# A change to a kernel

A Trainium2 kernel in raw Bass. Each change is traced through the code before it is run; then its result is given, and at the end why.

## The inputs

From the reference program:

~~~python
kernel_name = 'mk_conv_seq_d2_conv_nchw256_r2_6fe9de'
~~~

The reference program's inputs, by name, type and shape:

~~~text
x: float32 [8, 128, 32, 32]
L0_conv_norm_w: float32 [128]
L0_conv_norm_b: float32 [128]
L0_conv_wq: float32 [128, 128]
L0_conv_bq: float32 [128]
L0_conv_wk: float32 [128, 128]
L0_conv_bk: float32 [128]
L0_conv_wv: float32 [128, 128]
L0_conv_bv: float32 [128]
L0_conv_wp: float32 [128, 128]
L0_conv_bp: float32 [128]
L1_conv_w1: float32 [49, 32]
L1_conv_b1: float32 [32]
L1_conv_w2: float32 [32, 3]
L1_conv_b2: float32 [3]
L1_conv_wr: float32 [128, 128]
~~~

## The kernel

This version passes the check below. Parts that the changes do not touch are left out, as marked.

~~~python
from contextlib import ExitStack
import numpy as np
import concourse.bass as bass
from concourse import mybir
F32 = mybir.dt.float32
F32R = mybir.dt.float32r
ALU = mybir.AluOpType
ACT = mybir.ActivationFunctionType
AX = mybir.AxisListType
B, C, SIDE = 8, 128, 32
N = SIDE * SIDE
P = 128
HALF = 512
TILES = N // P
GROUPS = 16
GN_EPS = 1e-6
SCALE = float(C) ** -0.5
TAPS = 7
NK = TAPS * TAPS
KEPS = 1e-8
NZ = 7
CH = 16 * NZ
NF = (NK + 1) // 2
UA = 2 * CH + 2 * NF
UB = 4 * NZ
UR = UA + TILES * UB
UW = TILES * UA + UB
HID = 32
T_U1, T_U2, T_PR, T_EX, T_COS = 0, HALF, 2 * HALF, 2 * HALF + 2 * P, 2 * HALF + 2 * P + 2 * CH
T_END = T_COS + N
M_EYE, M_AVG, M_MASK, M_SEL = 0, P, 2 * P, 2 * P + 16
M_XY = M_SEL + NF
M_ONES = M_XY + 2
M_MEAN = M_ONES + NK
M_TR = M_MEAN + 1
M_END = M_TR + NK
ML_P2, ML_P = 0, 1
ML_ABS, ML_BIG = 3, 5
ML_TINY, ML_RB = 6, 7
ML_S, ML_A = 8, 10
ML_SQ, ML_N2, ML_NR = 12, 14, 15
ML_M, ML_D = 16, 17
ML_GE = 18
ML_SC, ML_SGN = 20, 22
ML_NN, ML_RN = 23, 24
ML_UV = 25
ML_LAM, ML_L2 = 27, 28
ML_E, ML_K, ML_RS = 29, 30, 31
ML_END = 32
GAM = 2 * NZ * CH
def shape_tables():
    h = np.arange(SIDE)
    z = np.stack([f(2 * np.pi * u * h / SIDE) for u in (13, 14, 15) for f in (np.cos, np.sin)]
                 + [np.cos(np.pi * h)], 1)
    z /= np.linalg.norm(z, axis=0)
    u = np.arange(-SIDE // 2, SIDE // 2)
    dft = np.exp(-2j * np.pi * np.outer(u, h) / SIDE) / np.sqrt(SIDE)
    r = TAPS // 2
    d = np.stack([np.exp(-2j * np.pi * a * h / SIDE) for a in range(-r, r + 1)])
    o = []
    for a in range(-r, r + 1):
        wrapped = np.zeros((SIDE, SIDE))
        for row in range(SIDE):
            if not 0 <= row + a < SIDE:
                wrapped[row, (row + a) % SIDE] = 1
        o.append(z.T @ (dft.conj().T @ wrapped @ dft) @ z)
    o = np.stack(o)
    taps = [(a, b) for a in range(TAPS) for b in range(TAPS)]
    ana = np.zeros((P, UW))
    centre = taps[:NF]
    for t in range(TILES):
        for hl in range(4):
            hh = 4 * t + hl
            for w in range(SIDE):
                row = hl * SIDE + w
                ana[row, t * UA + w * NZ:t * UA + (w + 1) * NZ] = z[hh]
                ph = np.array([2 * np.pi * ((a - r) * hh + (b - r) * w) / SIDE for a, b in centre])
                ana[row, t * UA + 2 * CH:t * UA + 2 * CH + NF] = np.cos(ph) / SIDE
                ana[row, t * UA + 2 * CH + NF:(t + 1) * UA] = -np.sin(ph) / SIDE
    for hl in range(4):
        for w in range(SIDE):
            ana[hl * SIDE + w, TILES * UA + hl * NZ:TILES * UA + (hl + 1) * NZ] = z[w]
    syn = np.zeros((P, T_END))
    for w in range(16):
        for q in range(NZ):
            syn[w * NZ + q, T_U1 + w:T_U1 + HALF:16] = -z[:, q]
            syn[w * NZ + q, T_U2 + w * SIDE:T_U2 + (w + 1) * SIDE] = -z[:, q]
    for c in range(2):
        for hl in range(16):
            for a in range(NZ):
                for q in range(NZ):
                    v = z[16 * c + hl, a]
                    syn[hl * NZ + q, T_PR + c * P + a * NZ + q] = v
                    syn[a * NZ + q, T_EX + c * CH + hl * NZ + q] = -v
    syn[:NK, T_COS:T_COS + N] = np.stack([np.outer(d[a], d[b]).real.ravel() for a, b in taps])
    g1 = np.stack([np.einsum("rs,w->swr", o[a], d[b]).real.reshape(NZ, -1) for a, b in taps])
    gam = g1.reshape(NK, NZ, 2, CH).transpose(0, 2, 1, 3).reshape(NK, -1)
    gam3 = np.stack([np.kron(o[a], o[b]).real for a, b in taps]).reshape(NK, -1)
    misc = np.zeros((P, M_END))
    misc[:, M_EYE:M_EYE + P] = np.eye(P)
    misc[:, M_AVG:M_AVG + P] = np.kron(np.eye(GROUPS), np.full((C // GROUPS,) * 2, GROUPS / C))
    for row in range(CH):
        misc[row, M_MASK + row // NZ] = 1
    for i, (a, b) in enumerate(taps):
        misc[i, M_SEL + min(i, NK - 1 - i)] = 1
        misc[i, M_XY:M_XY + 2] = (b - r, a - r)
        misc[b * TAPS + a, M_TR + i] = 1
    misc[:, M_ONES:M_ONES + NK] = 1
    misc[:, M_MEAN] = 1.0 / C
    f = np.float32
    return {"ana": ana.astype(f), "syn": syn.astype(f), "gam": gam.astype(f),
            "gam3": gam3.astype(f), "misc": misc.astype(f)}
def attention_filter_kernel(nc, x, norm_w, norm_b, wq, bq, wk, bk, wv, bv, wp, bp, w1, b1, w2, b2,
                            wr, ana, syn, gam, gam3, misc, out):
    x_v = x.rearrange("b c h w -> b c (h w)")
    out_v = out.rearrange("b c h w -> c b (h w)")
    with ExitStack() as ctx:
        def sb(name, shape, dt=F32):
            return ctx.enter_context(nc.sbuf_tensor(name, shape, dt))
        def sem(name):
            return ctx.enter_context(nc.semaphore(name))
        X = sb("X", [P, B * N])
        T = sb("T", [P, N])
        HNH, HNL = sb("HNH", [P, N], F32R), sb("HNL", [P, N], F32R)
        QH, QL = sb("QH", [P, N], F32R), sb("QL", [P, N], F32R)
        KH, KL = sb("KH", [P, N], F32R), sb("KL", [P, N], F32R)
        VH, VL = sb("VH", [P, TILES, P], F32R), sb("VL", [P, TILES, P], F32R)
        E = sb("E", [P, 4 * N])
        ETH = sb("ETH", [P, 2 * TILES * HALF], F32R)
        ETL = sb("ETL", [P, 2 * TILES * HALF], F32R)
        XTH, XTL = sb("XTH", [P, TILES, P], F32R), sb("XTL", [P, TILES, P], F32R)
        R = sb("R", [P, B * UR])
        ANH, ANL = sb("ANH", [P, UW], F32R), sb("ANL", [P, UW], F32R)
        SYN = sb("SYN", [P, T_END])
        MISC = sb("MISC", [P, M_END])
        WRAW = E[:, 0:5 * P].rearrange("p (i c) -> p i c", i=5)
        WT = E[:, 5 * P:9 * P].rearrange("p (i c) -> p i c", i=4)
        WPT = E[:, 9 * P:10 * P]
        WH, WL = sb("WH", [P, 4, P], F32R), sb("WL", [P, 4, P], F32R)
        VEC = sb("VEC", [P, 6])
        BQS, BVP = sb("BQS", [P, 1]), sb("BVP", [P, 1])
        STAT = sb("STAT", [P, 12])
        MV = sb("MV", [P, 2])
        GM, GD, GS = sb("GM", [P, 1]), sb("GD", [P, 1]), sb("GS", [P, 1])
        GA, GB = sb("GA", [P, 1]), sb("GB", [P, 1])
        MINUS_HALF, ONE = sb("MINUS_HALF", [P, 1]), sb("ONE", [P, 1])
        UNUSED = sb("UNUSED", [P, 1])
        NMX, RS, RI = sb("NMX", [P, 2]), sb("RS", [P, 4]), sb("RI", [P, 4])
        W1, B1, W2 = sb("W1", [NK, HID]), sb("B1", [HID, 1]), sb("W2", [HID, 3])
        W2R, B2 = sb("W2R", [HID, 3, NK]), sb("B2", [NK, 3])
        C25, W1S, HIDV = sb("C25", [NF, B]), sb("W1S", [NF, HID]), sb("HIDV", [HID, B])
        ML = sb("ML", [NK, ML_END, B])
        FR = R[:, :].rearrange("p (b u) -> p b u", b=B)[:, :, 2 * CH:2 * CH + 2 * NF]
        K = sb("K", [NK, 2 * B])
        G3S = sb("G3S", [NK, P])
        PS = ctx.enter_context(nc.psum_tensor("PS", [P, 8 * HALF], F32))
        eye = MISC[:, M_EYE:M_EYE + P]
        avg = MISC[:, M_AVG:M_AVG + P]
        QI, KI, VI, RI_ = 0, 1, 2, 3
        def s_bank(t):
            return PS[:, (t % 2) * N:(t % 2 + 1) * N]
        def bank(i, n=HALF, parts=P):
            return PS[0:parts, i * HALF:i * HALF + n]
        ET_BANK, PV_BANK, MISC_BANK = 4, 6, 7
        GN1_AT, GN2_AT, W1S_AT = 256, 288, 320
        LAST_PV_BANK, LAST_U_BANK = 0, 1
        MIX_BANK = (7, 5)
        at = [0]
        def carve(n):
            a = at[0]
            at[0] += n
            return ETH[:, a:a + n], ETL[:, a:a + n]
        SYH, SYL = carve(T_END)
        RTH, RTL = carve(4 * P)
        V3H, V3L = carve(P)
        VTH, VTL = carve(4 * P)
        GH, GL = carve(4 * CH)
        ZH, ZL = carve(N)
        KBH, KBL = carve(P)
        GAMS, GAM3S = E[0:NK, 0:GAM], E[0:NK, GAM:GAM + NK * NK]
        KHAT, KX, ZF, GF = E[:, 0:N], E[:, N:2 * N], E[:, 2 * N:3 * N], E[:, 3 * N:3 * N + 4 * CH]
        RST = T[:, 0:4 * P]
        R3S = T[0:NK, 4 * P:5 * P]
        GC = T[0:CH, 5 * P:5 * P + B * 4 * NZ]
        G3C = E[0:NK, 3 * N + 4 * CH:3 * N + 4 * CH + B * NK]
        names = """
            d_x0 d_xs d_w d_w2 d_vec d_misc d_ana d_syn d_mlp d_gam d_out
            g_one p_wt v_wpt v_wt p_bvp v_bvp v_bqs a_wh v_wl a_ah g_al v_w2r p_w1s v_w1s a_root
            v_st p_gn1 p_gn2 v_gn g_gn v_t a_hh v_hl g_hl
            p_q a_qh v_ql p_k a_kh v_kl p_v a_vh v_vl
            p_s v_mx a_exp v_ri g_scl p_tr a_hi v_lo
            p_pv v_x1 g_x1 p_xt a_xh v_xl p_u a_ur
            v_m2 a_mag p_c25 v_c25 p_hid v_hid p_par v_ml v_n2 a_nr a_lam v_ex a_ex p_sum v_k p_kt
            p_g v_g a_sh v_syl
            g_rst p_rt a_rth v_rtl p_r3 a_r3 v_g3s p_v3 a_v3h v_v3l v_gf a_gh v_gl p_vt a_vth v_vtl
            a_kbh v_kbl p_kh a_kh2 g_kx p_z v_z a_zh g_zl p_o v_o""".split()
        s = {n: sem(n) for n in names}
        block = ctx.enter_context(nc.Block())
        def passes(hi1, lo1, hi2, lo2):
            return ((hi1, hi2), (hi1, lo2), (lo1, hi2))
        def attention(run, eng):
            run(0, True, False, True)
            with eng.Fori(1, B - 1) as b:
                run(b, True, True, True)
            run(B - 1, True, True, False)
            run(B, False, True, False)
        def synthesis(first, step, eng):
            first()
            step(0, 3)
            with eng.Fori(1, B - 3) as i:
                step(i, 3)
            for i in range(B - 3, B):
                step(i, B - 1 - i)
        def is_later(n):
            return not isinstance(n, int) or n > 0
        @block.sync
        def _(sp):
            sp.dma_start(MISC[:], misc).then_inc(s["d_misc"], 16)
            for i, w in ((0, wq), (1, wk), (4, wr)):
                sp.dma_start(WRAW[:, i, :], w).then_inc(s["d_w"], 16)
# ... lines 221 to 224 left out
            sp.dma_start(W2[:], w2).then_inc(s["d_mlp"], 16)
            sp.dma_start(B2[:], b2.rearrange("(a c) -> a c", a=1).broadcast_to([NK, 3]))\
                .then_inc(s["d_mlp"], 16)
            for b in range(1, B):
                sp.dma_start(X[:, b * N:(b + 1) * N], x_v[b]).then_inc(s["d_xs"], 16)
            sp.dma_start(SYN[:], syn).then_inc(s["d_syn"], 16)
            sp.wait_ge(s["p_tr"], 2 * TILES * B)
            sp.dma_start(GAMS, gam).then_inc(s["d_gam"], 16)
# ... lines 233 to 239 left out
        def _(pe):
            def mm(o, a, b_, start, stop):
                return pe.matmul(o, a, b_, start=start, stop=stop)
            pe.wait_ge(s["d_misc"], 16)
            def group_norm_mean(n, bk_):
                pe.wait_ge(s["v_st"], 3 * n + 3)
                mm(bank(bk_)[:, GN1_AT:GN1_AT + 1], avg, MV[:, 0:1], True, True).then_inc(s["p_gn1"], 1)
            def group_norm_variance(n, bk_):
                pe.wait_ge(s["v_gn"], 8 * n + 3)
                mm(bank(bk_)[:, GN2_AT:GN2_AT + 1], avg, GD[:], True, True).then_inc(s["p_gn2"], 1)
            group_norm_mean(0, PV_BANK)
            pe.wait_ge(s["d_w"], 16 * 3)
# ... lines 252 to 259 left out
            mm(bank(PV_BANK)[:, 0:P], WRAW[:, 2, :], WPT, True, True)
            mm(bank(PV_BANK)[:, P:P + 1], WPT, VEC[:, 4:5], True, True).then_inc(s["p_bvp"], 1)
            def project(w, done, base):
                for h in range(2):
                    o = PS[:, base + h * HALF:base + (h + 1) * HALF]
                    for n, (a, r) in enumerate(passes(WH[:, w, :], WL[:, w, :],
                                                      HNH[:, h * HALF:(h + 1) * HALF],
                                                      HNL[:, h * HALF:(h + 1) * HALF])):
                        ins = mm(o, a, r, n == 0, n == 2)
                    ins.then_inc(s[done], 1)
            def scores(b, t):
                q0 = slice(t * P, (t + 1) * P)
                for n, (a, r) in enumerate(passes(QH[:, q0], QL[:, q0], KH, KL)):
                    for h in range(2):
                        ins = mm(s_bank(t)[:, h * HALF:(h + 1) * HALF], a,
                                 r[:, h * HALF:(h + 1) * HALF], n == 0, n == 2)
                ins.then_inc(s["p_s"], 1)
# ... lines 277 to 302 left out
            def x1_transposes(p, h):
                pe.wait_ge(s["v_x1"], 2 * p + h + 1)
                for j in range(4):
                    c0 = h * HALF + j * P
                    ins = pe.transpose(bank(MISC_BANK)[:, j * P:(j + 1) * P], T[:, c0:c0 + P], eye)
                ins.then_inc(s["p_xt"], 1)
            def project_v(b, h):
                for j in range(4):
                    t0 = (4 * h + j) * P
                    for n, (a, r) in enumerate(passes(HNH[:, t0:t0 + P], HNL[:, t0:t0 + P],
                                                      WH[:, VI, :], WL[:, VI, :])):
                        ins = mm(bank(MISC_BANK)[:, j * P:(j + 1) * P], a, r, n == 0, n == 2)
                ins.then_inc(s["p_v"], 1)
            def in_tile(t, o):
                rows = slice(TILES * UA, UW)
                for n, (a, r) in enumerate(passes(XTH[:, t, :], XTL[:, t, :],
                                                  ANH[:, rows], ANL[:, rows])):
                    ins = mm(o[:, UA + t * UB:UA + (t + 1) * UB], a, r, n == 0, n == 2)
                return ins
            def over_tiles(t, o):
                cols = slice(t * UA, (t + 1) * UA)
                for n, (a, r) in enumerate(passes(XTH[:, t, :], XTL[:, t, :],
                                                  ANH[:, cols], ANL[:, cols])):
                    mm(o[:, 0:UA], a, r, t == 0 and n == 0, t == TILES - 1 and n == 2)
# ... lines 327 to 336 left out
            def rt(n):
# ... lines 338 to 345 left out
                ins.then_inc(s["p_rt"], 1)
            def r3(n, after_mix=True):
                pe.wait_ge(s["v_rtl"], n + 1)
                pe.wait_ge(s["v_syl"], 1)
                if after_mix:
                    pe.wait_ge(s["v_o"], 2 * n - 2)
                m = 0
                for c in range(2):
                    w = slice(T_PR + c * P, T_PR + (c + 1) * P)
                    d_ = slice((2 + c) * P, (3 + c) * P)
                    for a, r in passes(SYH[0:CH, w], SYL[0:CH, w], RTH[0:CH, d_], RTL[0:CH, d_]):
                        ins = mm(bank(5)[:, 0:P], a, r, m == 0, m == 5)
                        m += 1
                ins.then_inc(s["p_r3"], 1)
            def v3(n):
                pe.wait_ge(s["a_r3"], n + 1)
                pe.wait_ge(s["v_g3s"], n + 1)
                mm(bank(5)[:, P:2 * P], G3S[:], R3S, True, True).then_inc(s["p_v3"], 1)
            def vt(n):
                pe.wait_ge(s["v_v3l"], n + 1)
                pe.wait_ge(s["v_gl"], n + 1)
                for i in range(4):
                    d_ = slice(i * P, (i + 1) * P)
                    g = slice(i * CH, (i + 1) * CH)
                    jobs = list(passes(GH[0:CH, g], GL[0:CH, g], RTH[0:CH, d_], RTL[0:CH, d_]))
                    if i >= 2:
                        w = slice(T_EX + (i - 2) * CH, T_EX + (i - 1) * CH)
                        jobs += passes(SYH[0:NK, w], SYL[0:NK, w], V3H[0:NK, :], V3L[0:NK, :])
                    for m, (a, r) in enumerate(jobs):
                        ins = mm(bank(6)[0:CH, d_], a, r, m == 0, m == len(jobs) - 1)
                ins.then_inc(s["p_vt"], 1)
            def khat(n, h):
                if h == 0:
                    pe.wait_ge(s["v_kbl"], n + 1)
                if is_later(n):
                    pe.wait_ge(s["a_kh2"], 2 * n + h - 1)
                w = slice(T_COS + h * HALF, T_COS + (h + 1) * HALF)
                for m, (a, r) in enumerate(passes(KBH[0:NK, :], KBL[0:NK, :],
                                                  SYH[0:NK, w], SYL[0:NK, w])):
                    ins = mm(bank(2 + h), a, r, m == 0, m == 2)
                ins.then_inc(s["p_kh"], 1)
            def z(b, h):
                pe.wait_ge(s["v_vtl"], b + 1)
                jobs = []
                d_ = slice((2 + h) * P, (3 + h) * P)
                for a, r in passes(VTH[0:CH, d_], VTL[0:CH, d_], SYH[0:CH, T_U2:T_U2 + HALF],
                                   SYL[0:CH, T_U2:T_U2 + HALF]):
                    jobs.append((bank(h), a, r))
                w = slice(T_U1 + h * 256, T_U1 + (h + 1) * 256)
                grid = bank(h).rearrange("c (h w) -> c h w", w=SIDE)
                for i in range(2):
                    d_ = slice(i * P, (i + 1) * P)
                    for a, r in passes(VTH[0:CH, d_], VTL[0:CH, d_], SYH[0:CH, w], SYL[0:CH, w]):
                        jobs.append((grid[:, :, 16 * i:16 * (i + 1)], a,
                                     r.rearrange("c (h w) -> c h w", w=16)))
                for m, (o, a, r) in enumerate(jobs):
                    ins = mm(o, a, r, m == 0, m == len(jobs) - 1)
                ins.then_inc(s["p_z"], 1)
            def mix(b, h):
                pe.wait_ge(s["g_zl"], 2 * b + h + 1)
                if is_later(b):
                    pe.wait_ge(s["v_o"], 2 * b + h - 1)
                d_ = slice(h * HALF, (h + 1) * HALF)
                for m, (a, r) in enumerate(passes(WH[:, RI_, :], WL[:, RI_, :], ZH[:, d_], ZL[:, d_])):
                    ins = mm(bank(MIX_BANK[h]), a, r, m == 0, m == 2)
                ins.then_inc(s["p_o"], 1)
            def image(b, cur, prev, nxt):
# ... lines 413 to 424 left out
                for t in range(TILES):
# ... lines 426 to 487 left out
                    if t == 6 and cur:
# ... lines 489 to 491 left out
                        else:
                            pe.wait_ge(s["d_mlp"], 16 * 4)
                            mm(bank(PV_BANK)[0:NF, W1S_AT:W1S_AT + HID],
                               MISC[0:NK, M_SEL:M_SEL + NF], W1[:], True, True)\
                                .then_inc(s["p_w1s"], 1)
                            pe.wait_ge(s["v_w1s"], 1)
# ... lines 498 to 503 left out
            A, D = bank(6), bank(7)
            pe.wait_ge(s["a_mag"], 1)
            for b in range(B):
                ins = mm(A[0:NF, b:b + 1], R[:, b * UR + 2 * CH + NF:b * UR + UA],
                         MISC[:, M_MEAN:M_MEAN + 1], True, True)
            ins.then_inc(s["p_c25"], 1)
            pe.wait_ge(s["v_c25"], 1)
            mm(D[0:HID, 0:B], W1S[:], C25[:], True, True).then_inc(s["p_hid"], 1)
            pe.wait_ge(s["v_hid"], 1)
            pe.wait_ge(s["v_w2r"], 1)
            for j in range(3):
                ins = mm(A[0:NK, 32 + j * B:32 + (j + 1) * B], W2R[:, j, :], HIDV[:], True, True)
            ins.then_inc(s["p_par"], 1)
            def kernel_and_borders():
                pe.wait_ge(s["a_ex"], 1)
                mm(A[0:NK, 64:64 + B], MISC[0:NK, M_ONES:M_ONES + NK], ML[:, ML_K, :], True, True)\
                    .then_inc(s["p_sum"], 1)
                pe.wait_ge(s["v_k"], 1)
                pe.wait_ge(s["d_gam"], 32)
                mm(D[0:NK, 128:128 + B], MISC[0:NK, M_TR:M_TR + NK], K[:, 0:B], True, True)\
                    .then_inc(s["p_kt"], 1)
                for i in range(NK):
                    mm(bank(4)[0:NK, i * B:(i + 1) * B], GAM3S[:, i * NK:(i + 1) * NK],
                       K[:, 0:B], True, True)
                pe.wait_ge(s["v_k"], 2)
                pe.wait_ge(s["a_r3"], 1)
                for i in range(2 * NZ):
                    ins = mm(bank(5)[0:CH, i * 2 * B:(i + 1) * 2 * B],
                             GAMS[:, i * CH:(i + 1) * CH], K[:], True, True)
                ins.then_inc(s["p_g"], 1)
            def first():
                kernel_and_borders()
                khat(0, 0)
                pe.wait_ge(s["v_g"], 3)
                v3(0)
                khat(0, 1)
                vt(0)
                rt(1)
# ... lines 542 to 557 left out
        def _(act):
# ... lines 559 to 566 left out
            act.wait_ge(s["v_wt"], 4)
            act.activation(WH[:], WT, ACT.Copy).then_inc(s["a_wh"], 1)
            def hn_hi(b):
                act.wait_ge(s["v_t"], b + 1)
                act.activation(HNH[:], T[:], ACT.Copy).then_inc(s["a_hh"], 1)
            hn_hi(0)
            act.wait_ge(s["d_ana"], 16)
            act.activation(ANH[:, 0:UA], R[:, 0:UA], ACT.Copy).then_inc(s["a_ur"], 1)
            act.activation(ANH[:, UA:UW], R[:, UA:UW], ACT.Copy).then_inc(s["a_ah"], 1)
            def project_hi(dst, base, bias, done, out_sem, b):
                for h in range(2):
                    act.wait_ge(s[done], 2 * b + h + 1)
                    act.activation(dst[:, h * HALF:(h + 1) * HALF],
                                   PS[:, base + h * HALF:base + (h + 1) * HALF], ACT.Identity,
                                   bias=bias).then_inc(s[out_sem], 1)
            def exp(b, t):
                act.wait_ge(s["v_mx"], TILES * b + t + 1)
                act.activation(E[:, (t % 4) * N:(t % 4 + 1) * N], s_bank(t), ACT.Exp,
                               bias=NMX[:, t % 2:t % 2 + 1],
                               accum_out=RS[:, t % 4:t % 4 + 1]).then_inc(s["a_exp"], 1)
            def et_hi(b, t):
                h, i = t // 4, t % 4
                et = ETH[:, :].rearrange("p (h j n) -> p h j n", h=2, j=TILES)
                for k in range(2):
                    act.wait_ge(s["p_tr"], 2 * (TILES * b + t) + k + 1)
                    act.activation(et[:, h, 4 * k:4 * k + 4, i * P:(i + 1) * P],
                                   bank(ET_BANK + k).rearrange("p (j n) -> p j n", j=4),
                                   ACT.Copy).then_inc(s["a_hi"], 1)
            def misc_hi(dst, done, n, out_sem):
                act.wait_ge(s[done], n)
                act.activation(dst, bank(MISC_BANK).rearrange("p (j n) -> p j n", j=4), ACT.Copy)\
                    .then_inc(s[out_sem], 1)
            def k_hi(n):
                act.wait_ge(s["v_k"], 1)
                if is_later(n):
                    act.wait_ge(s["p_kh"], 2 * n)
                act.activation(KBH[0:NK, :], K[:, bass.ds(n, 1)].broadcast_to([NK, P]), ACT.Copy)\
                    .then_inc(s["a_kbh"], 1)
            def g_hi(n):
                act.wait_ge(s["v_gf"], n + 1)
                if is_later(n):
                    act.wait_ge(s["p_vt"], n)
                act.activation(GH[0:CH, :], GF[0:CH, :], ACT.Copy).then_inc(s["a_gh"], 1)
            def khat_copy(n, h):
                act.wait_ge(s["p_kh"], 2 * n + h + 1)
                if is_later(n):
                    act.wait_ge(s["g_kx"], 2 * n + h - 1)
                act.activation(KHAT[:, h * HALF:(h + 1) * HALF], bank(2 + h), ACT.Copy)\
                    .then_inc(s["a_kh2"], 1)
            def copy(dst, src, done, n, out_sem):
                act.wait_ge(s[done], n)
                act.activation(dst, src, ACT.Copy).then_inc(s[out_sem], 1)
            def z_hi(b, h):
                d_ = slice(h * HALF, (h + 1) * HALF)
                copy(ZH[:, d_], ZF[:, d_], "v_z", 2 * b + h + 1, "a_zh")
            def rt_hi(n):
                copy(RTH[0:CH, :], bank(4, HALF, CH), "p_rt", n + 1, "a_rth")
            def r3_copy(n):
                copy(R3S, bank(5, P, NK), "p_r3", n + 1, "a_r3")
            def v3_hi(n):
                copy(V3H[0:NK, :], PS[0:NK, 5 * HALF + P:5 * HALF + 2 * P], "p_v3", n + 1, "a_v3h")
            def vt_hi(n):
                copy(VTH[0:CH, :], bank(6, HALF, CH), "p_vt", n + 1, "a_vth")
            def image(b, cur, prev, nxt):
                p = b - 1
                if not cur:
                    act.wait_ge(s["a_root"], 1)
                    act.activation(UNUSED[:], ONE[:], ACT.Sqrt).then_inc(s["a_root"], 1)
                if cur:
                    if not prev:
                        act.wait_ge(s["v_bqs"], 1)
                    project_hi(QH, 0, BQS[:, 0:1], "p_q", "a_qh", b)
                    project_hi(KH, N, VEC[:, 3:4], "p_k", "a_kh", b)
                for t in range(TILES):
                    if prev and t == 0:
                        et_hi(p, 6)
                    if cur and t >= 2:
                        et_hi(b, t - 2)
                    if prev and t == 1:
                        et_hi(p, 7)
                    if cur:
                        exp(b, t)
                    if nxt and t == (TILES - 1 if prev else TILES - 2):
                        hn_hi(b + 1)
                    if prev:
                        if t == 2 and not cur:
                            act.wait_ge(s["d_syn"], 16)
                            act.wait_ge(s["p_pv"], 2 * p + 1)
                            act.activation(SYH, SYN[:], ACT.Copy).then_inc(s["a_sh"], 1)
                        if t == 5 and not cur:
                            rt_hi(0)
                        if t == 2:
                            misc_hi(XTH[:, 0:4, :], "p_xt", 2 * p + 1, "a_xh")
                    if cur:
                        if t == 4:
                            misc_hi(VH[:, 0:4, :], "p_v", 2 * b + 1, "a_vh")
                        if t == 5:
                            misc_hi(VH[:, 4:8, :], "p_v", 2 * b + 2, "a_vh")
                    if prev:
                        if t == 6:
                            misc_hi(XTH[:, 4:8, :], "p_xt", 2 * p + 2, "a_xh")
                        if t == 7:
                            act.wait_ge(s["p_u"], p + 1)
                            act.activation(R[:, bass.ds(p * UR, UR)],
                                           bank(MISC_BANK if cur else LAST_U_BANK, UR), ACT.Copy)\
                                .then_inc(s["a_ur"], 1)
                            if not cur:
                                act.wait_ge(s["g_x1"], 2 * B)
                                r3_copy(0)
            attention(image, act)
            act.wait_ge(s["v_m2"], 2)
            act.activation(FR[:, :, NF:2 * NF], FR[:, :, 0:NF], ACT.Sqrt).then_inc(s["a_mag"], 1)
            def roots():
                act.wait_ge(s["v_n2"], 1)
                act.activation(ML[:, ML_NR, :], ML[:, ML_N2, :], ACT.Sqrt).then_inc(s["a_nr"], 1)
                act.activation(ML[:, ML_LAM, :], ML[:, ML_P2, :], ACT.Exp).then_inc(s["a_lam"], 1)
            def first():
                roots()
                act.wait_ge(s["v_ex"], 1)
                act.activation(ML[:, ML_K, :], ML[:, ML_E, :], ACT.Exp, scale=-1.0)\
                    .then_inc(s["a_ex"], 1)
                k_hi(0)
                g_hi(0)
# ... lines 690 to 714 left out
        def _(dve):
            TT, TS, STT = dve.tensor_tensor, dve.tensor_scalar, dve.scalar_tensor_tensor
            def stats(n):
                for h in range(2):
                    dve.bn_stats(STAT[:, 6 * h:6 * h + 6], X[:, bass.ds(n * N + h * HALF, HALF)])\
                        .then_inc(s["v_st"], 1)
                dve.wait_ge(s["v_st"], 3 * n + 2)
            def stats_end():
                dve.bn_aggr(MV[:], STAT[:]).then_inc(s["v_st"], 1)
            def group_norm_a(n, bk_):
                dve.wait_ge(s["p_gn1"], n + 1)
                TT(GM[:], bank(bk_)[:, GN1_AT:GN1_AT + 1], MV[:, 0:1], ALU.subtract).then_inc(s["v_gn"], 1)
                dve.wait_ge(s["v_gn"], 8 * n + 1)
                TT(GS[:], GM[:], GM[:], ALU.mult).then_inc(s["v_gn"], 1)
                dve.wait_ge(s["v_gn"], 8 * n + 2)
                TT(GD[:], GS[:], MV[:, 1:2], ALU.add).then_inc(s["v_gn"], 1)
            def group_norm_b(n, bk_):
                dve.wait_ge(s["p_gn2"], n + 1)
                TS(GS[:], bank(bk_)[:, GN2_AT:GN2_AT + 1], GN_EPS, None, ALU.add).then_inc(s["v_gn"], 1)
# ... lines 734 to 759 left out
            def hn(b):
                TS(T[:], X[:, bass.ds(b * N, N)], GA[:], GB[:],
                   ALU.mult, ALU.add).then_inc(s["v_t"], 1)
            hn(0)
            dve.wait_ge(s["a_wh"], 1)
            TT(WL[:], WT, WH[:].bitcast(F32), ALU.subtract).then_inc(s["v_wl"], 1)
            dve.wait_ge(s["a_hh"], 1)
            TT(HNL[:], T[:], HNH[:].bitcast(F32), ALU.subtract).then_inc(s["v_hl"], 1)
            dve.wait_ge(s["v_bvp"], 1)
            def project_lo(dst, hi, base, bias, done, out_sem, b):
                for h in range(2):
                    d_ = slice(h * HALF, (h + 1) * HALF)
                    dve.wait_ge(s[done], 2 * b + h + 1)
                    STT(out=dst[:, d_], in0=PS[:, base + h * HALF:base + (h + 1) * HALF],
                        scalar=bias, in1=hi[:, d_].bitcast(F32), op0=ALU.add, op1=ALU.subtract)\
                        .then_inc(s[out_sem], 1)
            def row_max(b, t):
                dve.wait_ge(s["p_s"], TILES * b + t + 1)
                dve.tensor_reduce(NMX[:, t % 2:t % 2 + 1], s_bank(t), AX.X, ALU.max, negate=True)\
                    .then_inc(s["v_mx"], 1)
            def row_sum(b, t):
                dve.wait_ge(s["a_exp"], TILES * b + t + 1)
                dve.reciprocal(RI[:, t % 4:t % 4 + 1], RS[:, t % 4:t % 4 + 1])\
                    .then_inc(s["v_ri"], 1)
            def et_lo(b, t):
                h, i = t // 4, t % 4
                etl, eth = (e[:, :].rearrange("p (h j n) -> p h j n", h=2, j=TILES)
                            for e in (ETL, ETH))
                for k in range(2):
                    dve.wait_ge(s["a_hi"], 2 * (TILES * b + t) + k + 1)
                    part = (slice(None), h, slice(4 * k, 4 * k + 4), slice(i * P, (i + 1) * P))
                    TT(etl[part], bank(ET_BANK + k).rearrange("p (j n) -> p j n", j=4),
                       eth[part].bitcast(F32), ALU.subtract).then_inc(s["v_lo"], 1)
            def misc_lo(lo, hi, done, n, out_sem):
                dve.wait_ge(s[done], n)
                TT(lo, bank(MISC_BANK).rearrange("p (j n) -> p j n", j=4), hi.bitcast(F32),
                   ALU.subtract).then_inc(s[out_sem], 1)
            def residual(p, h, pv=PV_BANK):
                dve.wait_ge(s["p_pv"], 2 * p + h + 1)
                STT(out=T[:, h * HALF:(h + 1) * HALF], in0=bank(pv), scalar=BVP[:, 0:1],
                    in1=X[:, bass.ds(p * N + h * HALF, HALF)], op0=ALU.add, op1=ALU.add)\
                    .then_inc(s["v_x1"], 1)
            def lo(dst, full, hi, done, n, out_sem):
                dve.wait_ge(s[done], n)
                TT(dst, full, hi.bitcast(F32), ALU.subtract).then_inc(s[out_sem], 1)
            def g_full(n):
                if is_later(n):
                    dve.wait_ge(s["v_gl"], n)
                gc = GC[:, bass.ds(n * 4 * NZ, 4 * NZ)]
                TT(GF[0:CH, :].rearrange("p (c w q) -> p c w q", c=4, w=16),
                   gc.rearrange("p (c a q) -> p c a q", c=4, a=1).broadcast_to([CH, 4, 16, NZ]),
                   MISC[0:CH, M_MASK:M_MASK + 16].rearrange("p (c w q) -> p c w q", c=1, q=1)
                   .broadcast_to([CH, 4, 16, NZ]), ALU.mult).then_inc(s["v_gf"], 1)
            def g3_copy(n):
                if is_later(n):
                    dve.wait_ge(s["p_v3"], n)
                dve.tensor_copy(G3S[:, 0:NK], G3C[:, bass.ds(n * NK, NK)]).then_inc(s["v_g3s"], 1)
            def k_lo(n):
                lo(KBL[0:NK, :], K[:, bass.ds(n, 1)].broadcast_to([NK, P]), KBH[0:NK, :],
                   "a_kbh", n + 1, "v_kbl")
            def g_lo(n):
                dve.wait_ge(s["v_gf"], n + 1)
                lo(GL[0:CH, :], GF[0:CH, :], GH[0:CH, :], "a_gh", n + 1, "v_gl")
            def rt_lo(n):
                lo(RTL[0:CH, :], bank(4, HALF, CH), RTH[0:CH, :], "a_rth", n + 1, "v_rtl")
            def v3_lo(n):
                lo(V3L[0:NK, :], PS[0:NK, 5 * HALF + P:5 * HALF + 2 * P], V3H[0:NK, :],
                   "a_v3h", n + 1, "v_v3l")
            def vt_lo(n):
                lo(VTL[0:CH, :], bank(6, HALF, CH), VTH[0:CH, :], "a_vth", n + 1, "v_vtl")
            def z_sum(b, h):
                d_ = slice(h * HALF, (h + 1) * HALF)
                dve.wait_ge(s["p_z"], 2 * b + h + 1)
                dve.wait_ge(s["g_kx"], 2 * b + h + 1)
                if is_later(b):
                    dve.wait_ge(s["g_zl"], 2 * b + h - 1)
                TT(ZF[:, d_], bank(h), KX[:, d_], ALU.add).then_inc(s["v_z"], 1)
            def result(b, h):
                dve.wait_ge(s["p_o"], 2 * b + h + 1)
                xs = X[:, bass.ds(b * N + h * HALF, HALF)]
                TT(xs, bank(MIX_BANK[h]), xs, ALU.add).then_inc(s["v_o"], 1)
            def image(b, cur, prev, nxt):
                p = b - 1
                if cur:
                    project_lo(QL, QH, 0, BQS[:, 0:1], "a_qh", "v_ql", b)
                    project_lo(KL, KH, N, VEC[:, 3:4], "a_kh", "v_kl", b)
                for t in range(TILES):
                    if prev and t == 0:
                        et_lo(p, 6)
                    if nxt and t == 4:
                        group_norm_a(b + 1, MISC_BANK)
                    if cur:
                        row_max(b, t)
                    if nxt and t == 4:
                        group_norm_b(b + 1, MISC_BANK)
                    if prev and t == 1:
                        et_lo(p, 7)
                    if cur and t >= 2:
                        et_lo(b, t - 2)
                    if cur:
                        if nxt and t == (TILES - 1 if prev else TILES - 2):
                            if prev:
                                dve.wait_ge(s["g_x1"], 2 * p + 2)
                                dve.wait_ge(s["p_xt"], 2 * p + 2)
                            hn(b + 1)
                        if nxt and t == 2:
                            dve.wait_ge(s["d_xs"], 16 * (B - 1))
                            stats(b + 1)
                        row_sum(b, t)
                        if nxt:
                            if t == 2:
                                stats_end()
                            if t == 5:
                                group_norm_c(b + 1)
                    if prev:
                        if t == 1:
                            residual(p, 0)
                            if not cur:
                                dve.wait_ge(s["a_sh"], 1)
                                TT(SYL, SYN[:], SYH.bitcast(F32), ALU.subtract)\
                                    .then_inc(s["v_syl"], 1)
                        if t == 2:
                            misc_lo(XTL[:, 0:4, :], XTH[:, 0:4, :], "a_xh", 2 * p + 1, "v_xl")
                        if t == 5:
                            if not cur:
                                rt_lo(0)
                            residual(p, 1, PV_BANK if cur else LAST_PV_BANK)
                    if cur:
                        if t == 4:
                            misc_lo(VL[:, 0:4, :], VH[:, 0:4, :], "a_vh", 2 * b + 1, "v_vl")
                        if t == 5:
                            misc_lo(VL[:, 4:8, :], VH[:, 4:8, :], "a_vh", 2 * b + 2, "v_vl")
                            if not prev:
                                dve.wait_ge(s["d_mlp"], 16 * 4)
                                dve.tensor_copy(W2R[:], W2[:, :].rearrange("p (j a) -> p j a", a=1)
                                                .broadcast_to([HID, 3, NK])).then_inc(s["v_w2r"], 1)
                                dve.wait_ge(s["p_w1s"], 1)
                                dve.tensor_copy(W1S[:], bank(PV_BANK)[0:NF, W1S_AT:W1S_AT + HID])\
                                    .then_inc(s["v_w1s"], 1)
                    if prev and t == 6:
                        misc_lo(XTL[:, 4:8, :], XTH[:, 4:8, :], "a_xh", 2 * p + 2, "v_xl")
            attention(image, dve)
            A, D = bank(6), bank(7)
            dve.wait_ge(s["a_ur"], B + 1)
            TT(FR, FR, FR, ALU.mult).then_inc(s["v_m2"], 1)
            dve.wait_ge(s["v_m2"], 1)
            TT(FR[:, :, 0:NF], FR[:, :, 0:NF], FR[:, :, NF:2 * NF], ALU.add)\
                .then_inc(s["v_m2"], 1)
            dve.wait_ge(s["p_c25"], 1)
            dve.tensor_copy(C25[:], A[0:NF, 0:B]).then_inc(s["v_c25"], 1)
            dve.wait_ge(s["p_hid"], 1)
            TS(HIDV[:], D[0:HID, 0:B], B1[:, 0:1], 0.0, ALU.add, ALU.max).then_inc(s["v_hid"], 1)
            ml = [0]
            def small(ins):
                ml[0] += 1
                ins.then_inc(s["v_ml"], 1)
            def settle():
                dve.wait_ge(s["v_ml"], ml[0])
            def m(i, n=1):
                return ML[:, i:i + n, :]
            def wide(i, n):
                return m(i).broadcast_to([NK, n, B])
            def params():
                dve.wait_ge(s["p_par"], 1)
                for j, row in enumerate((ML_P, ML_P + 1, ML_P2)):
                    small(TS(ML[:, row, :], A[0:NK, 32 + j * B:32 + (j + 1) * B], B2[:, j:j + 1],
                             None, ALU.add))
                settle()
            def mlp_kernel():
# ... lines 929 to 944 left out
                settle()
                TT(m(ML_N2), m(ML_SQ), m(ML_SQ + 1), ALU.add).then_inc(s["v_n2"], 1)
                small(TS(m(ML_GE), m(ML_S + 1), 0.0, None, ALU.is_lt))
                small(TS(m(ML_GE + 1), m(ML_S + 1), 0.0, None, ALU.is_ge))
                small(TS(m(ML_SGN), m(ML_S), 0.0, None, ALU.is_ge))
                settle()
                small(TS(m(ML_SGN), m(ML_SGN), 2.0, -1.0, ALU.mult, ALU.add))
                dve.wait_ge(s["a_nr"], 1)
                small(TT(m(ML_M), m(ML_A + 1), m(ML_NR), ALU.add))
                settle()
# ... lines 955 to 964 left out
                settle()
                x_, y_ = MISC[0:NK, M_XY:M_XY + 1], MISC[0:NK, M_XY + 1:M_XY + 2]
                small(TS(m(ML_UV, 2), m(ML_SC, 2), x_, None, ALU.mult))
                dve.wait_ge(s["a_lam"], 1)
                small(TS(m(ML_L2), m(ML_LAM), KEPS, None, ALU.add))
                settle()
                small(STT(out=m(ML_UV), in0=m(ML_SC + 1), scalar=y_, in1=m(ML_UV), op0=ALU.mult,
                          op1=ALU.subtract))
                small(STT(out=m(ML_UV + 1), in0=m(ML_SC), scalar=y_, in1=m(ML_UV + 1),
                          op0=ALU.mult, op1=ALU.add))
# ... lines 975 to 982 left out
                settle()
                small(TT(m(ML_UV, 2), m(ML_UV, 2), m(ML_LAM, 2), ALU.mult))
                settle()
                TT(m(ML_E), m(ML_UV), m(ML_UV + 1), ALU.add).then_inc(s["v_ex"], 1)
                dve.wait_ge(s["p_sum"], 1)
                small(TS(ML[:, ML_RS, :], A[0:NK, 64:64 + B], KEPS, None, ALU.add))
                settle()
                small(dve.reciprocal(m(ML_RS), m(ML_RS)))
                settle()
                TT(K[:, 0:B], ML[:, ML_K, :], ML[:, ML_RS, :], ALU.mult).then_inc(s["v_k"], 1)
                dve.wait_ge(s["p_kt"], 1)
                dve.tensor_copy(K[:, B:2 * B], D[0:NK, 128:128 + B]).then_inc(s["v_k"], 1)
            def borders():
                dve.wait_ge(s["g_one"], 3)
                dve.wait_ge(s["p_g"], 1)
                for g in range(2):
                    dve.tensor_copy(GC.rearrange("p (b c) -> p c b", b=B)
                                    [:, g * 2 * NZ:(g + 1) * 2 * NZ, :],
                                    bank(5)[0:CH, 0:4 * NZ * B]
                                    .rearrange("p (c b) -> p c b", b=2 * B)
                                    [:, :, g * B:(g + 1) * B]).then_inc(s["v_g"], 1)
                dve.tensor_copy(G3C.rearrange("p (b c) -> p c b", b=B),
                                bank(4)[0:NK, 0:NK * B].rearrange("p (c b) -> p c b", b=B))\
                    .then_inc(s["v_g"], 1)
                dve.wait_ge(s["v_g"], 3)
# ... lines 1008 to 1040 left out
        def _(pool):
            TT = pool.tensor_tensor
            pool.memset(MINUS_HALF[:], -0.5).then_inc(s["g_one"], 1)
            pool.memset(ONE[:], 1.0).then_inc(s["g_one"], 1)
            pool.memset(G3S[:], 0.0).then_inc(s["g_one"], 1)
            pool.wait_ge(s["g_one"], 1)
            def rstd(n):
                pool.wait_ge(s["v_gn"], 8 * n + 4)
                TT(GD[:], GS[:], MINUS_HALF[:], ALU.pow).then_inc(s["g_gn"], 1)
            def hn_lo(b):
                pool.wait_ge(s["a_hh"], b + 1)
                TT(HNL[:], T[:], HNH[:].bitcast(F32), ALU.subtract).then_inc(s["g_hl"], 1)
            rstd(0)
            pool.wait_ge(s["a_ah"], 1)
            TT(ANL[:], R[:, 0:UW], ANH[:].bitcast(F32), ALU.subtract).then_inc(s["g_al"], 1)
            def scale(b, t):
                pool.wait_ge(s["v_ri"], TILES * b + t + 1)
                e = E[:, (t % 4) * N:(t % 4 + 1) * N]
                TT(e, e, RI[:, t % 4:t % 4 + 1].broadcast_to([P, N]), ALU.mult)\
                    .then_inc(s["g_scl"], 1)
            def keep_x1(p, h):
                pool.wait_ge(s["v_x1"], 2 * p + h + 1)
                pool.tensor_copy(X[:, bass.ds(p * N + h * HALF, HALF)],
                                 T[:, h * HALF:(h + 1) * HALF]).then_inc(s["g_x1"], 1)
# ... lines 1065 to 1074 left out
            def k_x1(n, h):
                d_ = slice(h * HALF, (h + 1) * HALF)
                pool.wait_ge(s["a_kh2"], 2 * n + h + 1)
                if is_later(n):
                    pool.wait_ge(s["v_z"], 2 * n + h - 1)
                TT(KX[:, d_], KHAT[:, d_], X[:, bass.ds(n * N + h * HALF, HALF)], ALU.mult)\
                    .then_inc(s["g_kx"], 1)
            def z_lo(b, h):
                d_ = slice(h * HALF, (h + 1) * HALF)
                pool.wait_ge(s["a_zh"], 2 * b + h + 1)
                TT(ZL[:, d_], ZF[:, d_], ZH[:, d_].bitcast(F32), ALU.subtract)\
                    .then_inc(s["g_zl"], 1)
            def image(b, cur, prev, nxt):
                p = b - 1
                for t in range(TILES):
                    if cur:
                        scale(b, t)
                    if prev and t == 1:
                        keep_x1(p, 0)
                    if not cur and t == 2:
                        rst(0)
                    if prev and t == 5:
                        keep_x1(p, 1)
                    if nxt and t == 4:
                        rstd(b + 1)
                    if nxt and not prev and t == 6:
                        hn_lo(b + 1)
                if nxt and prev:
                    hn_lo(b + 1)
            attention(image, pool)
            def first():
                rst(1)
                k_x1(0, 0)
                k_x1(0, 1)
                rst(2)
            def step(i, more):
                z_lo(i, 0)
                z_lo(i, 1)
                if more:
                    k_x1(i + 1, 0)
                    k_x1(i + 1, 1)
                if more > 2:
                    rst(i + 3)
            synthesis(first, step, pool)
_ORDER = ["x", "L0_conv_norm_w", "L0_conv_norm_b", "L0_conv_wq", "L0_conv_bq", "L0_conv_wk",
          "L0_conv_bk", "L0_conv_wv", "L0_conv_bv", "L0_conv_wp", "L0_conv_bp", "L1_conv_w1",
          "L1_conv_b1", "L1_conv_w2", "L1_conv_b2", "L1_conv_wr"]
def kernel(**inputs):
# ... lines 1123 to 1128 left out
    for name, a in named:
        arrays[f"in_{name}"] = a
        args.append(nc.dram_tensor(f"in_{name}", a.shape, mybir.dt.from_np(a.dtype),
                                   kind="ExternalInput").ap())
    out = nc.dram_tensor("out_0", (B, C, SIDE, SIDE), F32, kind="ExternalOutput").ap()
# ... lines 1134 to 1137 left out
~~~

## The check

Each version is built for the chip and then run in the instruction-level simulator with its race detector on. The run must end, and the outputs must be finite and agree with the reference within bounds. A version can fail by a data race, a semaphore race, a deadlock, NaN or inf, wrong values, a read of memory that it has not written, or a refusal by the build. The simulator fills memory that was never written with NaN and refuses most reads of bytes that still belong to an earlier tile.

## Change 1, to the kernel above

~~~diff
--- before.py
+++ after.py
@@ -28,8 +28,10 @@
 HID = 32
 T_U1, T_U2, T_PR, T_EX, T_COS = 0, HALF, 2 * HALF, 2 * HALF + 2 * P, 2 * HALF + 2 * P + 2 * CH
 T_END = T_COS + N
+K_MID, K_LO, K_ROWS = 32, 64, 96
+LO = 64
 M_EYE, M_AVG, M_MASK, M_SEL = 0, P, 2 * P, 2 * P + 16
-M_XY = M_SEL + NF
+M_XY = M_SEL + K_ROWS
 M_ONES = M_XY + 2
 M_MEAN = M_ONES + NK
 M_TR = M_MEAN + 1
@@ -91,8 +93,11 @@
                 for q in range(NZ):
                     v = z[16 * c + hl, a]
                     syn[hl * NZ + q, T_PR + c * P + a * NZ + q] = v
-                    syn[a * NZ + q, T_EX + c * CH + hl * NZ + q] = -v
-    syn[:NK, T_COS:T_COS + N] = np.stack([np.outer(d[a], d[b]).real.ravel() for a, b in taps])
+                    for half in (0, LO):
+                        syn[half + a * NZ + q, T_EX + c * CH + hl * NZ + q] = -v
+    for third in (0, K_MID, K_LO):
+        syn[third:third + NF, T_COS:T_COS + N] = \
+            np.stack([np.outer(d[a], d[b]).real.ravel() for a, b in centre])
     g1 = np.stack([np.einsum("rs,w->swr", o[a], d[b]).real.reshape(NZ, -1) for a, b in taps])
     gam = g1.reshape(NK, NZ, 2, CH).transpose(0, 2, 1, 3).reshape(NK, -1)
     gam3 = np.stack([np.kron(o[a], o[b]).real for a, b in taps]).reshape(NK, -1)
@@ -102,7 +107,8 @@
     for row in range(CH):
         misc[row, M_MASK + row // NZ] = 1
     for i, (a, b) in enumerate(taps):
-        misc[i, M_SEL + min(i, NK - 1 - i)] = 1
+        for third in (0, K_MID, K_LO):
+            misc[i, M_SEL + third + min(i, NK - 1 - i)] = 1
         misc[i, M_XY:M_XY + 2] = (b - r, a - r)
         misc[b * TAPS + a, M_TR + i] = 1
     misc[:, M_ONES:M_ONES + NK] = 1
@@ -152,6 +158,7 @@
         ML = sb("ML", [NK, ML_END, B])
         FR = R[:, :].rearrange("p (b u) -> p b u", b=B)[:, :, 2 * CH:2 * CH + 2 * NF]
         K = sb("K", [NK, 2 * B])
+        K3 = sb("K3", [K_ROWS, B])
         G3S = sb("G3S", [NK, P])
         PS = ctx.enter_context(nc.psum_tensor("PS", [P, 8 * HALF], F32))
         eye = MISC[:, M_EYE:M_EYE + P]
@@ -172,11 +179,11 @@
             return ETH[:, a:a + n], ETL[:, a:a + n]
         SYH, SYL = carve(T_END)
         RTH, RTL = carve(4 * P)
-        V3H, V3L = carve(P)
+        V3 = carve(P)[0]
         VTH, VTL = carve(4 * P)
         GH, GL = carve(4 * CH)
         ZH, ZL = carve(N)
-        KBH, KBL = carve(P)
+        KB = carve(P)[0]
         GAMS, GAM3S = E[0:NK, 0:GAM], E[0:NK, GAM:GAM + NK * NK]
         KHAT, KX, ZF, GF = E[:, 0:N], E[:, N:2 * N], E[:, 2 * N:3 * N], E[:, 3 * N:3 * N + 4 * CH]
         RST = T[:, 0:4 * P]
@@ -190,7 +197,7 @@
             p_q a_qh v_ql p_k a_kh v_kl p_v a_vh v_vl
             p_s v_mx a_exp v_ri g_scl p_tr a_hi v_lo
             p_pv v_x1 g_x1 p_xt a_xh v_xl p_u a_ur
-            v_m2 a_mag p_c25 v_c25 p_hid v_hid p_par v_ml v_n2 a_nr a_lam v_ex a_ex p_sum v_k p_kt
+            v_m2 a_mag p_c25 v_c25 p_hid v_hid p_par v_ml v_n2 a_nr a_lam v_ex a_ex p_sum v_k p_kt p_k3 v_k3
             p_g v_g a_sh v_syl
             g_rst p_rt a_rth v_rtl p_r3 a_r3 v_g3s p_v3 a_v3h v_v3l v_gf a_gh v_gl p_vt a_vth v_vtl
             a_kbh v_kbl p_kh a_kh2 g_kx p_z v_z a_zh g_zl p_o v_o""".split()
@@ -370,20 +377,19 @@
                     jobs = list(passes(GH[0:CH, g], GL[0:CH, g], RTH[0:CH, d_], RTL[0:CH, d_]))
                     if i >= 2:
                         w = slice(T_EX + (i - 2) * CH, T_EX + (i - 1) * CH)
-                        jobs += passes(SYH[0:NK, w], SYL[0:NK, w], V3H[0:NK, :], V3L[0:NK, :])
+                        jobs += [(SYH[:, w], V3), (SYL[0:NK, w], V3[0:NK, :])]
                     for m, (a, r) in enumerate(jobs):
                         ins = mm(bank(6)[0:CH, d_], a, r, m == 0, m == len(jobs) - 1)
                 ins.then_inc(s["p_vt"], 1)
             def khat(n, h):
                 if h == 0:
+                    pe.wait_ge(s["v_syl"], 2)
                     pe.wait_ge(s["v_kbl"], n + 1)
                 if is_later(n):
                     pe.wait_ge(s["a_kh2"], 2 * n + h - 1)
                 w = slice(T_COS + h * HALF, T_COS + (h + 1) * HALF)
-                for m, (a, r) in enumerate(passes(KBH[0:NK, :], KBL[0:NK, :],
-                                                  SYH[0:NK, w], SYL[0:NK, w])):
-                    ins = mm(bank(2 + h), a, r, m == 0, m == 2)
-                ins.then_inc(s["p_kh"], 1)
+                mm(bank(2 + h), KB[0:K_ROWS, :], SYH[0:K_ROWS, w], True, True)\
+                    .then_inc(s["p_kh"], 1)
             def z(b, h):
                 pe.wait_ge(s["v_vtl"], b + 1)
                 jobs = []
@@ -522,6 +528,8 @@
                 pe.wait_ge(s["d_gam"], 32)
                 mm(D[0:NK, 128:128 + B], MISC[0:NK, M_TR:M_TR + NK], K[:, 0:B], True, True)\
                     .then_inc(s["p_kt"], 1)
+                mm(D[0:K_ROWS, 160:160 + B], MISC[0:NK, M_SEL:M_SEL + K_ROWS], K[:, 0:B],
+                   True, True).then_inc(s["p_k3"], 1)
                 for i in range(NK):
                     mm(bank(4)[0:NK, i * B:(i + 1) * B], GAM3S[:, i * NK:(i + 1) * NK],
                        K[:, 0:B], True, True)
@@ -597,10 +605,11 @@
                 act.activation(dst, bank(MISC_BANK).rearrange("p (j n) -> p j n", j=4), ACT.Copy)\
                     .then_inc(s[out_sem], 1)
             def k_hi(n):
-                act.wait_ge(s["v_k"], 1)
+                act.wait_ge(s["v_k3"], 1)
                 if is_later(n):
                     act.wait_ge(s["p_kh"], 2 * n)
-                act.activation(KBH[0:NK, :], K[:, bass.ds(n, 1)].broadcast_to([NK, P]), ACT.Copy)\
+                act.activation(KB[0:K_ROWS, :], K3[:, bass.ds(n, 1)].broadcast_to([K_ROWS, P]),
+                               ACT.Copy)\
                     .then_inc(s["a_kbh"], 1)
             def g_hi(n):
                 act.wait_ge(s["v_gf"], n + 1)
@@ -624,7 +633,7 @@
             def r3_copy(n):
                 copy(R3S, bank(5, P, NK), "p_r3", n + 1, "a_r3")
             def v3_hi(n):
-                copy(V3H[0:NK, :], PS[0:NK, 5 * HALF + P:5 * HALF + 2 * P], "p_v3", n + 1, "a_v3h")
+                copy(V3, bank(5)[:, P:2 * P], "p_v3", n + 1, "a_v3h")
             def vt_hi(n):
                 copy(VTH[0:CH, :], bank(6, HALF, CH), "p_vt", n + 1, "a_vth")
             def image(b, cur, prev, nxt):
@@ -813,9 +822,12 @@
             def g3_copy(n):
                 if is_later(n):
                     dve.wait_ge(s["p_v3"], n)
-                dve.tensor_copy(G3S[:, 0:NK], G3C[:, bass.ds(n * NK, NK)]).then_inc(s["v_g3s"], 1)
+                dve.tensor_copy(G3S[:, :].rearrange("p (s c) -> p s c", s=2)[:, :, 0:NK],
+                                G3C[:, bass.ds(n * NK, NK)].rearrange("p (s c) -> p s c", s=1)
+                                .broadcast_to([NK, 2, NK])).then_inc(s["v_g3s"], 1)
             def k_lo(n):
-                lo(KBL[0:NK, :], K[:, bass.ds(n, 1)].broadcast_to([NK, P]), KBH[0:NK, :],
+                kb = KB[K_LO:K_ROWS, :]
+                lo(kb, K3[K_LO:K_ROWS, bass.ds(n, 1)].broadcast_to([K_ROWS - K_LO, P]), kb,
                    "a_kbh", n + 1, "v_kbl")
             def g_lo(n):
                 dve.wait_ge(s["v_gf"], n + 1)
@@ -823,8 +835,7 @@
             def rt_lo(n):
                 lo(RTL[0:CH, :], bank(4, HALF, CH), RTH[0:CH, :], "a_rth", n + 1, "v_rtl")
             def v3_lo(n):
-                lo(V3L[0:NK, :], PS[0:NK, 5 * HALF + P:5 * HALF + 2 * P], V3H[0:NK, :],
-                   "a_v3h", n + 1, "v_v3l")
+                lo(V3[LO:P, :], bank(5)[LO:P, P:2 * P], V3[LO:P, :], "a_v3h", n + 1, "v_v3l")
             def vt_lo(n):
                 lo(VTL[0:CH, :], bank(6, HALF, CH), VTH[0:CH, :], "a_vth", n + 1, "v_vtl")
             def z_sum(b, h):
@@ -876,8 +887,12 @@
                             residual(p, 0)
                             if not cur:
                                 dve.wait_ge(s["a_sh"], 1)
-                                TT(SYL, SYN[:], SYH.bitcast(F32), ALU.subtract)\
+                                TT(SYL[:, 0:T_COS], SYN[:, 0:T_COS],
+                                   SYH[:, 0:T_COS].bitcast(F32), ALU.subtract)\
                                     .then_inc(s["v_syl"], 1)
+                                mid = SYH[K_MID:K_LO, T_COS:T_END]
+                                TT(mid, SYN[K_MID:K_LO, T_COS:T_END], mid.bitcast(F32),
+                                   ALU.subtract).then_inc(s["v_syl"], 1)
                         if t == 2:
                             misc_lo(XTL[:, 0:4, :], XTH[:, 0:4, :], "a_xh", 2 * p + 1, "v_xl")
                         if t == 5:
@@ -992,6 +1007,8 @@
                 TT(K[:, 0:B], ML[:, ML_K, :], ML[:, ML_RS, :], ALU.mult).then_inc(s["v_k"], 1)
                 dve.wait_ge(s["p_kt"], 1)
                 dve.tensor_copy(K[:, B:2 * B], D[0:NK, 128:128 + B]).then_inc(s["v_k"], 1)
+                dve.wait_ge(s["p_k3"], 1)
+                dve.tensor_copy(K3[:], D[0:K_ROWS, 160:160 + B]).then_inc(s["v_k3"], 1)
             def borders():
                 dve.wait_ge(s["g_one"], 3)
                 dve.wait_ge(s["p_g"], 1)
~~~

### Trace

1. The diff in order.
 - Constants: `K_MID, K_LO, K_ROWS = 32, 64, 96`, `LO = 64`; the selector block of `MISC` grows from 25 to 96 columns.
 - `syn`: T_EX rows are duplicated at 64; T_COS holds 25 taps at rows 0, 32 and 64.
 - `misc`: the selector is repeated at columns 0, 32 and 64.
 - New `K3` [96, 8]. `V3` and `KB` replace hi/lo pairs. New semaphores `p_k3` and `v_k3`.
 - PE: `vt` uses stacked `V3`; `khat` is one matmul of 96 rows and waits `v_syl` 2; a new matmul goes to `D[0:K_ROWS, 160:168]`, bank 7.
 - ACT: `k_hi` fills `KB`; `v3_hi` fills 128 rows of `V3`.
 - DVE: `g3_copy` writes two column blocks; `k_lo` and `v3_lo` work in place on upper rows; `SYL` is formed only below T_COS; `mid` is rewritten in `SYH`; a new copy from `D` to `K3` is added.

2. Space. Large buffers in bytes per partition: X 32768, T 4096, HN 8192, Q and K 16384, V 8192, E 16384, ETH and ETL 65536, XT 8192, R 15936, AN 17760, SYN 10112, WH and WL 4096. With MISC at 398 + 71 = 469 columns, 1876 bytes, these give 209524. The small printed buffers add 2728, `K3`'s 32 included, for 212252. Usable space is about 208 KiB, so about 600 remain. Rounding each tensor up to 32 bytes costs about 516 more and still fits. The Trainium skill (SBUF) gives this limit only as approximately 208 KiB, so a small doubt stays. The carve total is unchanged: each `carve(P)[0]` still consumes both halves.

3. Is the folded kernel arithmetic right? `M_SEL + third + min(i, NK - 1 - i)` sums taps i and 48-i; tap 24 lands once, on column 24. The real part of a tap is a cosine, equal for opposite taps, so 25 taps suffice. `KB` rows 0..63 hold the rounded value; rows 64..95 become the residual. `SYH` rows 0..24 hold the rounded cosine, 32..56 the cosine residual, 64..88 the rounded cosine. The product is hi·hi + hi·lo + lo·hi, the old three passes. Rows 25..31, 57..63 and 89..95 are zero in both tables. `W1S` still takes the first 25 selector columns. Values hold.

4. Is `V3` right? After `g3_copy`, `G3S` columns 0..48 and 64..112 carry the same block, and the pool memset zeroes the rest. `v3` writes all 128 rows of `bank(5)[:, P:2 * P]`. ACT rounds all rows, then `V3[LO:P, :]` becomes the residual. `SYH[:, w]` against `V3` gives hi·hi plus hi·lo, and `SYL[0:NK, w]` with `V3[0:NK, :]` gives the third term. T_EX rows 49..63 and 113..127 are zero. No unwritten row is read.

5. Is the in-place work ordered? `v3_lo` waits `a_v3h` n+1, and `vt` waits `v_v3l` n+1. For n=0 these are 1 and 1; for n=4, 5 and 5; for n=7, 8 and 8. `k_lo` waits `a_kbh` n+1; `khat` waits `v_kbl` n+1; the next `k_hi` waits `p_kh` 2n, so both halves have read `KB`. DVE's read of `K3` follows its write through ACT: `v_k3` 1, then `a_kbh`. These chains close.

6. Does the `mid` rewrite disturb `SYH`? ACT finishes `SYH` before `a_sh`. The first subtraction reads columns below T_COS, and `mid` occupies T_COS upward in rows 32..63. Only `khat` reads those columns, after `pe.wait_ge(s["v_syl"], 2)`. `r3` waits for 1 and reads T_PR, which the first subtraction covers. Both increments come from DVE in order. The unformed T_COS part of `SYL` has no printed reader. Start partitions 32 and 64 match between each instruction's inputs and output.

7. Could the new semaphores deadlock? PE issues the transposition matmul with `p_kt`, then the selector matmul with `p_k3`, then the GAM3S matmuls, then waits `v_k` 2. DVE waits `p_kt`, increments `v_k` to 2, waits `p_k3`, increments `v_k3`. PE waits for nothing between its two increments, so both sides advance. ACT's `k_hi(0)` waits `v_k3` 1, which arrives.

8. What orders the two accesses to bank 7 in that same stretch? `A, D = bank(6), bank(7)`. PE writes `D[0:NK, 128:128 + B]` and increments `p_kt`. With no wait it then writes `D[0:K_ROWS, 160:160 + B]`. DVE, released by `p_kt` 1, executes `dve.tensor_copy(K[:, B:2 * B], D[0:NK, 128:128 + B])`. The columns 128..135 and 160..167 are disjoint, so no bytes are shared. The bank is the same, and rows 0..48 and 0..95 share quadrants 0 and 1. The Trainium skill (PSUM) says a TensorE write and a VectorE read of one bank and quadrant collide even at disjoint columns, and that guards must go by bank rather than by address.

9. Does any other wait close it? DVE's copy needs only `p_kt`, which fires as the first matmul completes, while the second is next on PE's queue. PE first hears that DVE's copy is done at `pe.wait_ge(s["v_k"], 2)`, after the new matmul and all 49 GAM3S matmuls. `d_gam` was waited before both. Before the change the next PE work was `bank(4)` and then, after `v_k` 2, `bank(5)`, so nothing touched bank 7 during the copy. The pair is unordered. DVE's later read at column 160 does wait `p_k3`; that one is sound.

10. Bank 5 wider reads: ACT now reads four quadrants, but `v3_lo` waits for ACT, and `vt` waits for `v3_lo`. No new overlap shows in the printed lines. Parts of `rt`, `step` and `first` are left out and are not judged.

11. Weighing. Arithmetic, initialisation and the handshakes hold; space is tight but adds up. The one open fault is the selector matmul into bank 7 beside DVE's copy from bank 7, with nothing ordering them. Whether they overlap depends on timing if the check looks only at simultaneous cycles; if it looks at ordering by bank, the fault is certain. The forecast is a data race of the PSUM bank kind, with a pass remaining possible if disjoint columns are tolerated.

Verdict before the run: it fails with a data race (chance of passing: 36 in 100).

### Result

The version failed with a data race.

~~~text
PsumBankConflict: PSUM bank conflict (core 0): DVE READ(PS) and the earlier PE WRITE(PS) both use PSUM bank 7, partitions 0-31, and nothing orders them: the earlier instruction is PE instruction #2064 and engine DVE is only synchronized with PE instructions through #2063.
Prior Instruction I-1153 :  PE Matmult out=[dt.float32@PS_set+3744:[[4096, 96], [1, 8]]] in=[dt.float32@K_set:[[16, 49], [1, 8]], dt.float32@MISC_set+272:[[469, 49], [1, 96]]] start_tensor_calc=True stop_tensor_calc=True tile_size=(64, 128) tile_position=(0, 0)  update:S[p_k3]++1
Current Instruction I-2630 : DVE TensorCopy wait:S[p_kt]>=1 out=[dt.float32@K_set+8:[[16, 49], [1, 8]]] in=[dt.float32@PS_set+3712:[[4096, 49], [1, 8]]]  update:S[v_k]++1
~~~

## Trying a fix

Steps 8 and 9 found this. PE #2064 is the selector matmul on `p_k3`, at bank 7 columns 160..167 (3744); DVE's copy reads columns 128..135 (3712), synchronized only through #2063 by `p_kt`. Waiting `p_k3` before that copy orders both matmuls ahead of it.

~~~diff
--- before.py
+++ after.py
@@ -1007,6 +1007,6 @@
                 TT(K[:, 0:B], ML[:, ML_K, :], ML[:, ML_RS, :], ALU.mult).then_inc(s["v_k"], 1)
                 dve.wait_ge(s["p_kt"], 1)
+                dve.wait_ge(s["p_k3"], 1)
                 dve.tensor_copy(K[:, B:2 * B], D[0:NK, 128:128 + B]).then_inc(s["v_k"], 1)
-                dve.wait_ge(s["p_k3"], 1)
                 dve.tensor_copy(K3[:], D[0:K_ROWS, 160:160 + B]).then_inc(s["v_k3"], 1)
             def borders():
~~~

Both DVE reads of `D` now follow the completion of the selector matmul, so bank 7 has no unordered pair here. PE has no wait between its `p_kt` and `p_k3` increments, so no cycle arises; counts, space and values stay the same. A later PE write to bank 7 follows `v_k3` through `k_hi`, `khat` and the `g_zl` chain. The remaining risk is a second fault in the folded tables or left-out lines, hidden by this early stop. Chance of passing: 88 in 100.

The patched version passed the check.

The pass confirms that waiting `p_k3` before the first copy orders both bank 7 matmuls ahead of DVE. The patched version was not run on a chip. It cures the fault and keeps the whole change. It gives up only the overlap of the copy into `K`'s second half with the selector matmul, and that overlap was the fault. In change 1 as first written, issuing that matmul after PE's `pe.wait_ge(s["v_k"], 2)` would order the pair from the other side; that was not run. The two cures must not be combined: PE would wait for `v_k` 2 while DVE, before the copy that raises it, waits for `p_k3`.

## Why change 1 failed

The rule is in the Trainium skill (PSUM): two engines may not use one bank and 32-partition quadrant at once. Before the change, PE's work between `p_kt` and `v_k` 2 went to `bank(4)` alone, so no second bank 7 access needed a guard.

The chip is exposed too: the skill says an overlap raises `PSUM_COLLISION` and mostly returns wrong data to the reader. Whether these two short accesses overlap in time was not run.

The trace in hindsight. The forecast was right, and steps 8 and 9 decided it.

The sums in step 2 recount: 209524 + 2728 = 212252, leaving about 600 bytes of about 208 KiB.

The result settles the doubt in step 11: the checker judges missing order by bank, so disjoint columns do not excuse the pair. The build also got past the space doubt of step 2, since the simulator ran. The patched version has the same `KB`, `V3` and `mid` code and passed, so the closings of steps 3 to 6 stand in the simulator. The patch moves the `p_k3` wait that step 7 traced; PE still waits for nothing between its two increments, so the reasoning of step 7 carries over. Step 10 left `rt`, `step` and `first` partly unjudged; the pass shows no fault there in the simulator.

To carry over. When a matmul is added between one that signals another engine and the wait for that engine's answer, check its output's PSUM bank and quadrants against the read just released; disjoint columns do not separate them.
